# A change to a kernel

A Trainium2 kernel in Tile for eight cores. Each change is traced through the code before it is run; then its result is given, and at the end why.

## The inputs

From the reference program:

~~~python
kernel_name = 'mk_flamingo_gated_d1_seqx_r4_4de3cc'
~~~

The reference program's inputs, by name, type and shape, before any split over the cores:

~~~text
x: bfloat16 [16, 256, 512]
ctx_2048: bfloat16 [16, 256, 512]
g_xattn: bfloat16 [1]
g_ffn: bfloat16 [1]
L0_xattn_Wh: bfloat16 [4, 128, 128]
L0_xattn_wg_w: bfloat16 [512, 512]
L0_xattn_wo_w: bfloat16 [512, 512]
L0_xattn_gn_gamma: bfloat16 [512]
L0_xattn_gn_beta: bfloat16 [512]
L0_ffn_gate_w: bfloat16 [8, 512]
L0_ffn_expert_gate: bfloat16 [8, 352, 512]
L0_ffn_expert_up: bfloat16 [8, 352, 512]
L0_ffn_expert_down: bfloat16 [8, 512, 352]
L0_ffn_shared_gate: bfloat16 [704, 512]
L0_ffn_shared_up: bfloat16 [704, 512]
L0_ffn_shared_down: bfloat16 [512, 704]
~~~

## The kernel

This version passes the check below.

~~~python
import numpy as np
import concourse.bass as bass
from concourse import mybir
F32 = mybir.dt.float32
BF = mybir.dt.bfloat16
ACT = mybir.ActivationFunctionType
OP = mybir.AluOpType
AX = ("core_a", "core_b", "hbm")
X = mybir.AxisListType.X
GROUPS = [list(range(8))]
C = 48
ET = mybir.EngineType
def input_shard_spec():
    return {"x": (None, AX, None)}
def _decay_table():
    H, S = 4, 256
    gam = 1.0 - 2.0 ** (-5.0 - np.arange(H, dtype=np.float64))
    idx = np.arange(S, dtype=np.float64)
    expo = idx[None, :] - idx[:, None]
    D = np.where(expo[None] <= 0, gam[:, None, None] ** np.minimum(expo, 0)[None], 0.0)
    D = D / np.sqrt(D.sum(axis=-1))[:, None, :] / np.sqrt(128.0)
    t = D.reshape(H, 8, 32, 2, 128).transpose(1, 4, 0, 3, 2)
    return np.ascontiguousarray(t.reshape(8, 128, H * 2 * 32)).astype(np.float32)
def _consts():
    c = np.zeros((128, 128 * 3 + C), np.float32)
    c[:, 0:128] = np.eye(128)
    c[:, 128:256] = np.triu(np.ones((128, 128)), 1)
    c[:, 256:384] = 1.0
    c[:, 384:] = np.arange(C)[None, :]
    return c
def kernel(tc, ins, outs):
    nc = tc.nc
    out = outs[0]
    x = ins["x"].rearrange("b s d -> (b s) d")
    ctx = ins["ctx_2048"].rearrange("b s d -> (b s) d")
    eg = ins["L0_ffn_expert_gate"].rearrange("e i h -> (e i) h")
    eu = ins["L0_ffn_expert_up"].rearrange("e i h -> (e i) h")
    ed = ins["L0_ffn_expert_down"].rearrange("e h i -> (e h) i")
    table = nc.inline_tensor(_decay_table(), name="decay_table")
    consts_d = nc.inline_tensor(_consts(), name="small_consts")
    pid = nc.gpsimd.partition_id()
    with tc.sbuf_pool(name="cst", bufs=1) as cst, tc.sbuf_pool(name="wts", bufs=1) as wts, \
            tc.sbuf_pool(name="pha", bufs=1) as pa, tc.psum_pool(name="ps", bufs=2) as ps:
        cons = cst.tile([128, 384 + C], BF, name="cons")
        ident, tri, ones, iota = cons[:, 0:128], cons[:, 128:256], cons[:, 256:384], cons[:, 384:384 + C]
        g2b = cst.tile([128, 2], BF, name="g2b")
        tg = cst.tile([128, 2], F32, name="tg")
        gnv = cst.tile([8, 128], BF, name="gnv")
        gb = cst.tile([128, 8], F32, name="gb")
        gamf, betf = gb[:, 0:4], gb[:, 4:8]
        ones512 = cst.tile([128, 128], BF, name="ones512")
        nc.vector.memset(ones512[:], 1.0 / 512)
        mhalf = cst.tile([128, 4], F32, name="mhalf")
        gw = cst.tile([8, 512], BF, name="gw")
        gwT = cst.tile([128, 4, 8], BF, name="gwT")
        x1 = cst.tile([128, 4, 512], F32, name="x1")
        hT = cst.tile([128, 4, 512], BF, name="hT")
        wgT_p = [wts.tile([128, 4, 704], BF, name=f"wge{e}") for e in range(4)]
        wuT_p = [wts.tile([128, 4, 704], BF, name=f"wue{e}") for e in range(4)]
        wdT_p = [wts.tile([128, 3, 1024], BF, name=f"wde{e}") for e in range(4)]
        wgT_e = [wgT_p[e // 2][:, :, (e % 2) * 352:(e % 2 + 1) * 352] for e in range(8)]
        wuT_e = [wuT_p[e // 2][:, :, (e % 2) * 352:(e % 2 + 1) * 352] for e in range(8)]
        wdT_e = [wdT_p[e // 2][:, :, (e % 2) * 512:(e % 2 + 1) * 512] for e in range(8)]
        wgT_s = wts.tile([128, 4, 704], BF, name="wgs")
        wuT_s = wts.tile([128, 4, 704], BF, name="wus")
        wdT_s = wts.tile([128, 6, 512], BF, name="wds")
        def mi(dt=F32, shape=(128, 512)):
            return ps.tile(list(shape), dt, name="mi", tag="mi", bufs=2)
        xs = pa.tile([128, 4, 512], BF, name="xs")
        Wh = pa.tile([128, 4, 128], BF, name="Wh")
        wg = pa.tile([128, 4, 512], BF, name="wg", tag="wg")
        wo = pa.tile([128, 4, 512], BF, name="wo")
        mask = pa.tile([128, 256], F32, name="mask")
        V = pa.tile([128, 32, 512], BF, name="V", tag="V")
        pct_cm = tc.sbuf_pool(name="pct", bufs=1)
        pct = pct_cm.__enter__()
        pieces = [2, 4, 4, 4, 2]
        cT, owner = [], []
        for i, n in enumerate(pieces):
            t = pct.tile([128, 4, n * 256], BF, name=f"cT{i}")
            cT.append(t)
            owner += [(t, k * 256) for k in range(n)]
        def load_ct(i):
            r0 = sum(pieces[:i]) * 256
            nc.sync.dma_start_transpose(out=cT[i][:], in_=ctx[r0:r0 + pieces[i] * 256, :])
        nc.sync.dma_start(out=xs[:, 0:2, :], in_=x[0:256, :].rearrange("(j p) d -> p j d", p=128))
        nc.sync.dma_start(out=xs[:, 2:4, :], in_=x[256:512, :].rearrange("(j p) d -> p j d", p=128))
        nc.gpsimd.dma_start(out=cons[:], in_=consts_d[:, :])
        nc.sync.dma_start(out=Wh[:], in_=ins["L0_xattn_Wh"].rearrange("h d e -> d h e"))
        load_ct(0)
        nc.gpsimd.dma_start(out=mask[:], in_=table[bass.ds(pid, 1), :, :].rearrange("o p f -> (o p) f"))
        load_ct(1)
        nc.sync.dma_start(out=wg[:], in_=ins["L0_xattn_wg_w"].rearrange("(k p) j -> p k j", p=128))
        load_ct(2)
        load_ct(3)
        load_ct(4)
        nc.sync.dma_start(out=wo[:], in_=ins["L0_xattn_wo_w"].rearrange("(k p) j -> p k j", p=128))
        nc.sync.dma_start_transpose(out=wgT_s[:], in_=ins["L0_ffn_shared_gate"][:, :])
        nc.sync.dma_start_transpose(out=wuT_s[:], in_=ins["L0_ffn_shared_up"][:, :])
        nc.sync.dma_start_transpose(out=wdT_s[:, 0:5, :], in_=ins["L0_ffn_shared_down"][:, 0:640])
        nc.sync.dma_start_transpose(out=wdT_s[:, 5:6, :], in_=ins["L0_ffn_shared_down"][:, 576:704])
        for e in range(4):
            nc.sync.dma_start_transpose(out=wgT_p[e][:], in_=eg[e * 704:(e + 1) * 704, :])
            nc.sync.dma_start_transpose(out=wuT_p[e][:], in_=eu[e * 704:(e + 1) * 704, :])
            nc.sync.dma_start_transpose(out=wdT_p[e][:, 0:2, :], in_=ed[e * 1024:(e + 1) * 1024, 0:256])
            nc.sync.dma_start_transpose(out=wdT_p[e][:, 2:3, :], in_=ed[e * 1024:(e + 1) * 1024, 224:352])
        sched = tc.manual_schedule(engines={ET.PE, ET.DVE, ET.Activation, ET.Pool})
        sched.__enter__()
        warm = cst.tile([128, 1], F32, name="warm")
        nc.vector.memset(warm[:], 0.0)
        nc.scalar.activation(warm[:], warm[:], ACT.Silu)
        nc.scalar.dma_start(out=gnv[0:4, :], in_=ins["L0_xattn_gn_gamma"].rearrange("(k p) -> k p", p=128))
        nc.scalar.dma_start(out=gnv[4:8, :], in_=ins["L0_xattn_gn_beta"].rearrange("(k p) -> k p", p=128))
        nc.scalar.dma_start(out=gw[:], in_=ins["L0_ffn_gate_w"][:, :])
        nc.scalar.dma_start(out=g2b[:, 0:1], in_=ins["g_xattn"].rearrange("(o n) -> o n", o=1).to_broadcast([128, 1]))
        nc.scalar.dma_start(out=g2b[:, 1:2], in_=ins["g_ffn"].rearrange("(o n) -> o n", o=1).to_broadcast([128, 1]))
        nc.vector.memset(mhalf[:], -0.5)
        nc.vector.memset(ones512[:], 1.0 / 512)
        AT = pa.tile([128, 8, 32], BF, name="AT")
        sc = ps.tile([128, 8, 32], F32, name="sc", tag="y", bufs=1)
        def scores(b):
            t, bo = owner[b]
            for h in range(4):
                for tt in range(2):
                    nc.tensor.matmul(sc[:, h * 2 + tt, :], lhsT=t[:, h, bo + tt * 128: bo + tt * 128 + 128],
                                     rhs=qT[:, h, b * 32:(b + 1) * 32], start=(b == 0 and h == 0 and tt == 0), stop=(b == 15),
                                     skip_group_check=True)
        def values(b, act=False):
            t, bo = owner[b]
            for tt in range(2):
                vp = ps.tile([128, 512], F32, name="vp", tag="vg", bufs=3)
                for h in range(4):
                    nc.tensor.matmul(vp[:, h * 128:(h + 1) * 128], lhsT=t[:, h, bo + tt * 128: bo + tt * 128 + 128],
                                     rhs=Wh[:, h, :], start=True, stop=True)
                (nc.vector.tensor_copy if tt and not act else nc.scalar.copy)(V[:, b * 2 + tt, :], vp[:])
        xl = pa.tile([128, 4, 512], BF, name="xl", tag="xlw")
        xlT = pa.tile([128, 4, 512], BF, name="xlT", tag="xlT")
        st = pa.tile([128, 4, 6], F32, name="st")
        mv = pa.tile([128, 4, 2], F32, name="mv")
        rs = pa.tile([128, 4], F32, name="rs")
        whT = pa.tile([128, 4, 128], BF, name="whT")
        Mh = pa.tile([128, 4, 128], BF, name="Mh")
        qT = pa.tile([128, 4, 512], BF, name="qT", tag="qT")
        tp = mi(BF)
        for h in range(4):
            nc.tensor.transpose(tp[:, h * 128:(h + 1) * 128], Wh[:, h, :], ident)
        nc.scalar.copy(whT[:].rearrange("p h e -> p (h e)"), tp[:])
        mp = mi()
        for h in range(4):
            nc.tensor.matmul(mp[:, h * 128:(h + 1) * 128], lhsT=whT[:, h, :], rhs=whT[:, h, :], start=True, stop=True)
        nc.scalar.copy(Mh[:].rearrange("p h e -> p (h e)"), mp[:])
        for j in range(4):
            nc.vector.bn_stats(st[:, j, :], xs[:, j, :])
            nc.vector.bn_aggr(mv[:, j, :], st[:, j, :])
            if j % 2:
                js = slice(j - 1, j + 1)
                nc.vector.tensor_scalar(rs[:, js], mv[:, js, 1], 1e-5, None, OP.add)
                nc.gpsimd.tensor_tensor(rs[:, js], rs[:, js], mhalf[:, js], OP.pow)
        for j in range(4):
            nc.vector.tensor_scalar(xl[:, j, :], xs[:, j, :], mv[:, j, 0:1], rs[:, j:j + 1], OP.subtract, OP.mult)
        values(0)
        for h in range(4):
            tp = mi(BF)
            for j in range(4):
                nc.tensor.transpose(tp[:, j * 128:(j + 1) * 128], xl[:, j, h * 128:(h + 1) * 128], ident)
            (nc.vector.tensor_copy if h % 2 else nc.scalar.copy)(xlT[:, h, :], tp[:])
        values(1)
        for h in range(4):
            qp = mi()
            nc.tensor.matmul(qp[:], lhsT=Mh[:, h, :], rhs=xlT[:, h, :], start=True, stop=True)
            (nc.vector.tensor_copy if h % 2 else nc.scalar.copy)(qT[:, h, :], qp[:])
        for b in range(2, 8):
            values(b)
            scores(b - 2)
        nc.scalar.activation(tg[:], g2b[:], ACT.Tanh)
        scores(6)
        scores(7)
        tp = mi(BF, (128, 40))
        nc.tensor.transpose(tp[:, 0:8], gnv[:], cons[0:8, 0:8])
        for k in range(4):
            nc.tensor.transpose(tp[:, 8 + k * 8:16 + k * 8], gw[:, k * 128:(k + 1) * 128], cons[0:8, 0:8])
        nc.vector.tensor_copy(gb[:], tp[:, 0:8])
        nc.vector.tensor_copy(gwT[:].rearrange("p k e -> p (k e)"), tp[:, 8:40])
        wT = pa.tile([128, 4, 512], BF, name="wT", tag="xlw")
        bW = pa.tile([128, 4, 512], BF, name="bW")
        def gate_w(j):
            wp = mi()
            for k in range(4):
                nc.tensor.matmul(wp[:], lhsT=wg[:, k, j * 128:(j + 1) * 128], rhs=xlT[:, k, :], start=(k == 0), stop=(k == 3))
            wr = pa.tile([128, 512], BF, name="wr", bufs=2)
            nc.scalar.activation(wr[:], wp[:], ACT.Relu)
            return wr
        def gate_scale(j, wr):
            nc.vector.tensor_scalar(wT[:, j, :], wr[:], gamf[:, j:j + 1], None, OP.mult)
            nc.vector.tensor_scalar(bW[:, j, :], wr[:], betf[:, j:j + 1], None, OP.mult)
        gate_scale(0, gate_w(0))
        scores(8)
        scores(9)
        gate_scale(1, gate_w(1))
        for b in range(10, 14):
            scores(b)
        wr2 = gate_w(2)
        wr3 = gate_w(3)
        scores(14)
        scores(15)
        am = pa.tile([128, 256], F32, name="am")
        nc.vector.tensor_tensor(am[:], sc[:].rearrange("p a s -> p (a s)"), mask[:], OP.mult)
        nc.vector.scalar_tensor_tensor(am[:], am[:], -1.0, am[:], OP.mult, OP.max)
        nc.vector.tensor_scalar(AT[:].rearrange("p a s -> p (a s)"), am[:], 1.0, None, OP.max)
        gate_scale(2, wr2)
        gate_scale(3, wr3)
        values(8, True)
        values(9, True)
        base = x1
        def base_mm(j):
            bp = mi() if j < 2 else ps.tile([128, 512], F32, name="bp", tag="oa", bufs=2)
            for k in range(4):
                nc.tensor.matmul(bp[:], lhsT=bW[:, k, j * 128:(j + 1) * 128], rhs=wo[:, k, :], start=(k == 0), stop=(k == 3))
            return bp
        def base_st(j, bp):
            nc.vector.scalar_tensor_tensor(base[:, j, :], bp[:], tg[:, 0:1], xs[:, j, :], OP.mult, OP.add)
        def base_of(j):
            base_st(j, base_mm(j))
        oso = [pa.tile([128, 2, 4, 256], BF, name="oso", tag="qT"), pa.tile([128, 2, 4, 256], BF, name="oso1")]
        def attend(hf):
            Os = oso[hf][:, 0, :, :]
            for hp in range(2):
                oT = ps.tile([128, 2, 256], F32, name="oT", tag="oa", bufs=2)
                for hi in range(2):
                    h = hp * 2 + hi
                    for b in range(8):
                        for tt in range(2):
                            nc.tensor.matmul(oT[:, hi, b * 32:(b + 1) * 32], lhsT=V[:, (hf * 8 + b) * 2 + tt, h * 128:(h + 1) * 128],
                                             rhs=AT[:, h * 2 + tt, :], start=(tt == 0), stop=(tt == 1))
                (nc.vector.tensor_copy if hp and not hf else nc.scalar.copy)(Os[:, hp * 2:hp * 2 + 2, :], oT[:])
        G2 = pa.tile([128, 2, 4, 256], BF, name="G2", tag="wg")
        def center(hf):
            Os, Oq = oso[hf][:, 0, :, :], oso[hf][:, 1, :, :]
            mu = mi(F32, (128, 256))
            for h in range(4):
                nc.tensor.matmul(mu[:], lhsT=ones512[:], rhs=Os[:, h, :], start=(h == 0), stop=(h == 3))
            for hp in range(2):
                hs = slice(hp * 2, hp * 2 + 2)
                nc.vector.tensor_tensor(Os[:, hs, :], Os[:, hs, :], mu[:].rearrange("p (o t) -> p o t", o=1).to_broadcast([128, 2, 256]), OP.subtract)
                nc.scalar.activation(Oq[:, hs, :], Os[:, hs, :], ACT.Square, scale=1.0 / 64.0)
        def center_g(hf):
            cs = slice(hf * 256, hf * 256 + 256)
            for hp in range(2):
                hs = slice(hp * 2, hp * 2 + 2)
                nc.vector.tensor_tensor(G2[:, hf, hs, :], oso[hf][:, 0, hs, :], wT[:, hs, cs], OP.mult)
        gst = [pa.tile([128, 3, 2], F32, name=f"gst{i}") for i in range(2)]
        rs2 = [pa.tile([128, 2], F32, name=f"rs2{i}") for i in range(2)]
        st2 = [pa.tile([128, 2, 6], F32, name=f"st2{i}") for i in range(2)]
        mv2 = [pa.tile([128, 2, 2], F32, name=f"mv2{i}") for i in range(2)]
        def stats(hf):
            Oq = oso[hf][:, 1, :, :]
            sp = mi(F32, (128, 2))
            for j in range(2):
                for h in range(4):
                    nc.tensor.matmul(sp[:, j:j + 1], lhsT=Oq[:, h, j * 128:(j + 1) * 128], rhs=ones[:, 0:1],
                                     start=(h == 0), stop=(h == 3))
            g = gst[hf]
            nc.vector.tensor_scalar(g[:, 0, :], sp[:], 4096.0 / 512, 1e-3, OP.mult, OP.add)
            nc.gpsimd.tensor_tensor(g[:, 1, :], g[:, 0, :], mhalf[:, 0:2], OP.pow)
        def project(hf, j):
            p1 = mi() if hf else ps.tile([128, 512], F32, name="p1", tag="vg", bufs=3)
            for k in range(4):
                nc.tensor.matmul(p1[:], lhsT=G2[:, hf, k, j * 128:(j + 1) * 128], rhs=wo[:, k, :], start=(k == 0), stop=(k == 3))
            return p1
        def residual(hf, j, p1):
            jj = hf * 2 + j
            if j == 0:
                nc.vector.tensor_scalar(gst[hf][:, 2, :], gst[hf][:, 1, :], tg[:, 0:1], None, OP.mult)
            nc.vector.scalar_tensor_tensor(x1[:, jj, :], p1[:], gst[hf][:, 2, j:j + 1], base[:, jj, :], OP.mult, OP.add)
            nc.vector.bn_stats(st2[hf][:, j, :], x1[:, jj, :])
            nc.vector.bn_aggr(mv2[hf][:, j, :], st2[hf][:, j, :])
            nc.vector.tensor_scalar(rs2[hf][:, j:j + 1], mv2[hf][:, j, 1:2], 1e-5, None, OP.add)
            nc.gpsimd.tensor_tensor(rs2[hf][:, j:j + 1], rs2[hf][:, j:j + 1], mhalf[:, 0:1], OP.pow)
        attend(0)
        values(10, True)
        center(0)
        center_g(0)
        base_of(0)
        stats(0)
        p1 = [project(0, 0)]
        bp1 = base_mm(1)
        p1.append(project(0, 1))
        values(11, True)
        values(12, True)
        hh = pa.tile([128, 4, 512], BF, name="hh", tag="xlT")
        def norm2(hf, j):
            jj = hf * 2 + j
            nc.vector.tensor_scalar(hh[:, jj, :], x1[:, jj, :], mv2[hf][:, j, 0:1], rs2[hf][:, j:j + 1], OP.subtract, OP.mult)
        def transpose_hh(hf, j):
            jj = hf * 2 + j
            tp = mi(BF)
            for h in range(4):
                nc.tensor.transpose(tp[:, h * 128:(h + 1) * 128], hh[:, jj, h * 128:(h + 1) * 128], ident)
            nc.vector.tensor_copy(hT[:, :, jj * 128:(jj + 1) * 128], tp[:].rearrange("p (h t) -> p h t", h=4))
        residual(0, 0, p1[0])
        base_st(1, bp1)
        residual(0, 1, p1[1])
        b2 = base_mm(2)
        norm2(0, 0)
        transpose_hh(0, 0)
        values(13, True)
        b3 = base_mm(3)
        norm2(0, 1)
        values(14, True)
        values(15, True)
        transpose_hh(0, 1)
        base_st(2, b2)
        base_st(3, b3)
        pct_cm.__exit__(None, None, None)
        with tc.sbuf_pool(name="pm", bufs=1) as pm:
            cwb = pm.tile([128, 4, 8], BF, name="cwb")
            Ph = [pa.tile([128, 2, 8, C], BF, name="Ph", tag="bW"), None]
            sl = pm.tile([128, 2, 8], F32, name="sl")
            fullest = pm.tile([1, 3], F32, name="fullest")
            fullest_i = pm.tile([1, 1], mybir.dt.int32, name="fullest_i")
            S = {}
            rt = {}
            bc = lambda a: a.to_broadcast([128, 2, 8])
            def logits_mm(hf):
                j0 = hf * 2
                lp = mi(F32, (128, 2, 8))
                for j in range(2):
                    for k in range(4):
                        nc.tensor.matmul(lp[:, j, :], lhsT=hT[:, k, (j0 + j) * 128:(j0 + j + 1) * 128], rhs=gwT[:, k, :], start=(k == 0), stop=(k == 3))
                r = pm.tile([128, 6, 2, 8], F32, name="r", bufs=2)
                lg, tt_, ee, sel, posm, m8 = (r[:, i, :, :] for i in range(6))
                selb = pm.tile([128, 2, 8], BF, name="selb", bufs=2)
                rt[hf] = (lg, tt_, ee, sel, posm, m8, selb)
                nc.vector.tensor_copy(lg, lp[:])
                for j in range(2):
                    nc.vector.max(m8[:, j, :], lg[:, j, :])
                nc.vector.tensor_tensor(sel, lg, bc(m8[:, :, 1:2]), OP.is_ge)
                nc.vector.tensor_copy(selb[:], sel)
                nc.vector.tensor_tensor(lg, lg, bc(m8[:, :, 0:1]), OP.subtract)
                nc.scalar.activation(tt_, lg, ACT.Tanh, scale=0.5)
                nc.vector.tensor_scalar(posm, sel, -1024.0, 1024.0, OP.mult, OP.add)
            def slots(hf):
                lg, tt_, ee, sel, posm, m8, selb = rt[hf]
                pp = mi(F32, (128, 3, 8))
                nc.tensor.matmul(pp[:, 0, :], lhsT=tri, rhs=selb[:, 0, :], start=True, stop=True)
                nc.tensor.matmul(pp[:, 1, :], lhsT=ones, rhs=selb[:, 0, :], start=True, stop=False)
                nc.tensor.matmul(pp[:, 1, :], lhsT=tri, rhs=selb[:, 1, :], start=False, stop=True)
                for j in range(2):
                    nc.tensor.matmul(pp[:, 2, :], lhsT=ones, rhs=selb[:, j, :], start=(j == 0), stop=(j == 1))
                nc.vector.tensor_tensor(posm, posm, pp[:, 0:2, :], OP.add)
                nc.vector.tensor_reduce(fullest[0:1, hf:hf + 1], pp[0:1, 2, :], axis=X, op=OP.max)
                if hf:
                    nc.vector.tensor_tensor(fullest[0:1, 2:3], fullest[0:1, 0:1], fullest[0:1, 1:2], OP.max)
                    nc.vector.tensor_copy(fullest_i[0:1, :], fullest[0:1, 2:3])
            def one_hot(hf, i):
                posm = rt[hf][4]
                j, e0 = i % 2, i // 2 * 4
                nc.vector.tensor_tensor(Ph[hf][:, j, e0:e0 + 4, :], posm[:, j, e0:e0 + 4].rearrange("p (e o) -> p e o", o=1).to_broadcast([128, 4, C]),
                                        iota.rearrange("p (o c) -> p o c", o=1).to_broadcast([128, 4, C]), OP.is_equal)
            def weights(hf):
                lg, tt_, ee, sel, posm, m8, selb = rt[hf]
                ss = pm.tile([128, 2, 2], F32, name="ss", bufs=2)
                nc.vector.tensor_scalar(ee, tt_, -1.0, 1.0, OP.mult, OP.add)
                nc.vector.tensor_scalar(tt_, tt_, 1.0, None, OP.add)
                nc.vector.reciprocal(ee, ee)
                nc.vector.tensor_tensor(ee, ee, tt_, OP.mult)
                nc.vector.reduce_sum(ss[:, :, 0], ee, axis=X)
                nc.vector.tensor_tensor(ee, ee, sel, OP.mult)
                nc.vector.reduce_sum(ss[:, :, 1], ee, axis=X)
                nc.vector.scalar_tensor_tensor(ss[:, :, 1], ss[:, :, 0], 1e-20, ss[:, :, 1], OP.mult, OP.add)
                nc.vector.reciprocal(ss[:, :, 1], ss[:, :, 1])
                nc.vector.tensor_tensor(cwb[:, hf * 2:hf * 2 + 2, :], ee, bc(ss[:, :, 1:2]), OP.mult)
            def slot_weights(hf):
                wsl = mi(F32, (128, 8))
                for e in range(8):
                    for j in range(2):
                        nc.tensor.matmul(wsl[0:C, e:e + 1], lhsT=Ph[hf][:, j, e, :], rhs=cwb[:, hf * 2 + j, e:e + 1], start=(j == 0), stop=(j == 1))
                nc.vector.tensor_copy(sl[0:C, hf, :], wsl[0:C, :])
            def scatter_mat(hf, q):
                s4 = pm.tile([128, 4, 256], BF, name="S", bufs=4)
                tp = mi(BF, (128, 4, 256))
                for e in range(4):
                    for j in range(2):
                        nc.tensor.transpose(tp[0:C, e, j * 128:(j + 1) * 128], Ph[hf][:, j, q * 4 + e, :], ident)
                nc.scalar.copy(s4[0:C, :, :], tp[0:C, :, :])
                S[hf, q] = s4
            ob = [pm.tile([128, 2, 512], BF, name=f"ob{i}") for i in range(2)]
            ev = pa.tile([128, 2, 8, 1024], BF, name="ev", tag="V")
            acc = {}
            I0S = [0, 128, 256, 384, 512, 576]
            def shared_m(a, m, hf, c0, n):
                gu = ps.tile([128, 512], F32, name="gu", tag="vg", bufs=3)
                for half, w in ((0, wgT_s), (1, wuT_s)):
                    for k in range(4):
                        nc.tensor.matmul(gu[:, half * 256 + c0:half * 256 + c0 + n], lhsT=w[:, k, I0S[m]:I0S[m] + 128],
                                         rhs=hT[:, k, hf * 256 + c0:hf * 256 + c0 + n], start=(k == 0), stop=(k == 3))
                s = pm.tile([128, 256], BF, name="s", bufs=2)
                nc.scalar.activation(s[:, 0:n], gu[:, c0:c0 + n], ACT.Silu)
                nc.vector.tensor_tensor(a[:, m, c0:c0 + n], s[:, 0:n], gu[:, 256 + c0:256 + c0 + n], OP.mult)
            def shared_down(a, j, dst, start, stop):
                for m in range(6):
                    n = 64 if m == 4 else 128
                    nc.tensor.matmul(dst[:], lhsT=a[0:n, m, j * 128:(j + 1) * 128], rhs=wdT_s[0:n, m, :], start=start and m == 0, stop=stop and m == 5)
            def new_acc(hf):
                acc[hf] = [ps.tile([128, 512], F32, name="acc", tag="oa", bufs=2) for _ in range(2)]
            def leftovers():
                cwo = pm.tile([128, 4, 8], F32, name="cwo")
                for hf in range(2):
                    sel, posm = rt[hf][3], rt[hf][4]
                    o = cwo[:, hf * 2:hf * 2 + 2, :]
                    nc.vector.scalar_tensor_tensor(o, posm, float(C), sel, OP.is_ge, OP.mult)
                    nc.vector.tensor_tensor(o, o, cwb[:, hf * 2:hf * 2 + 2, :], OP.mult)
                    nc.vector.tensor_scalar(o, o, tg[:, 1:2], None, OP.mult)
                for e in range(8):
                    for hf in range(2):
                        a = pm.tile([128, 6, 256], BF, name="a", bufs=2)
                        for m, i0 in enumerate([0, 128, 224]):
                            gu = ps.tile([128, 512], F32, name="gu", tag="vg", bufs=3)
                            for half, w in ((0, wgT_e[e]), (1, wuT_e[e])):
                                for k in range(4):
                                    nc.tensor.matmul(gu[:, half * 256:(half + 1) * 256], lhsT=w[:, k, i0:i0 + 128],
                                                     rhs=hT[:, k, hf * 256:(hf + 1) * 256], start=(k == 0), stop=(k == 3))
                            s = pm.tile([128, 256], BF, name="s", bufs=2)
                            nc.scalar.activation(s[:], gu[:, 0:256], ACT.Silu)
                            nc.vector.tensor_tensor(a[:, m, :], s[:], gu[:, 256:512], OP.mult)
                        for j in range(2):
                            yp = mi()
                            for m in range(3):
                                n = 96 if m == 1 else 128
                                nc.tensor.matmul(yp[:], lhsT=a[0:n, m, j * 128:(j + 1) * 128], rhs=wdT_e[e][0:n, m, :], start=(m == 0), stop=(m == 2))
                            jj = hf * 2 + j
                            nc.vector.scalar_tensor_tensor(x1[:, jj, :], yp[:], cwo[:, jj, e:e + 1], x1[:, jj, :], OP.mult, OP.add)
            xes, gus, aes, yes = {}, {}, {}, {}
            def r_gather(hf, e):
                xp = mi(F32, (128, 4 * C))
                for c in range(4):
                    for j in range(2):
                        nc.tensor.matmul(xp[:, c * C:(c + 1) * C], lhsT=hh[:, hf * 2 + j, c * 128:(c + 1) * 128],
                                         rhs=Ph[hf][:, j, e, :], start=(j == 0), stop=(j == 1))
                xe = pm.tile([128, 4, C], BF, name="xe", bufs=2)
                nc.vector.tensor_copy(xe[:].rearrange("p c n -> p (c n)"), xp[:])
                xes[hf, e] = xe
            def r_gateup(hf, e):
                xe = xes.pop((hf, e))
                gp, up = (ps.tile([128, 3 * C], F32, name="gu", tag="vg", bufs=3) for _ in range(2))
                s = pm.tile([128, 3 * C], BF, name="se", bufs=2)
                ae = pm.tile([128, 3 * C], BF, name="ae", bufs=2)
                for p_, w in ((gp, wgT_e[e]), (up, wuT_e[e])):
                    for m, i0 in enumerate([0, 128, 224]):
                        for k in range(4):
                            nc.tensor.matmul(p_[:, m * C:(m + 1) * C], lhsT=w[:, k, i0:i0 + 128], rhs=xe[:, k, :], start=(k == 0), stop=(k == 3))
                    if p_ is gp:
                        nc.scalar.activation(s[:], gp[:], ACT.Silu)
                nc.vector.tensor_tensor(ae[:], s[:], up[:], OP.mult)
                aes[hf, e] = ae
            def r_down(hf, e):
                ae = aes.pop((hf, e))
                yp = ps.tile([128, 512], F32, name="yp", tag="y", bufs=1)
                for m in range(3):
                    n = 96 if m == 1 else 128
                    nc.tensor.matmul(yp[0:C, :], lhsT=ae[0:n, m * C:(m + 1) * C], rhs=wdT_e[e][0:n, m, :], start=(m == 0), stop=(m == 2))
                ye = pm.tile([128, 512], BF, name="ye", bufs=2)
                nc.scalar.activation(ye[0:C, :], yp[0:C, :], ACT.Copy, scale=sl[0:C, hf, e:e + 1])
                yes[hf, e] = ye
            def r_scatter(hf, e, start, stop):
                ye = yes.pop((hf, e))
                for j in range(2):
                    nc.tensor.matmul(acc[hf][j][:], lhsT=S[hf, e // 4][0:C, e % 4, j * 128:(j + 1) * 128], rhs=ye[0:C, :],
                                     start=start, stop=stop)
            def finish_tile(hf, j):
                nc.vector.scalar_tensor_tensor(ob[hf][:, j, :], acc[hf][j][:], tg[:, 1:2], x1[:, hf * 2 + j, :], OP.mult, OP.add)
            def emit(cc, hf):
                inc = cc.remote_dma_broadcast_einops(ev[:, hf, :, :], ob[hf][:].rearrange("p j d -> p (j d)"),
                                                     remote_sem=cc.sems[hf], repeat="R p f -> S p R f")
                cc.wait_inc(cc.sems[hf], inc, acquire=[ev[:, hf, :, :]])
                for j in range(2):
                    for b4 in range(4):
                        b = (hf * 2 + j) * 4 + b4
                        nc.sync.dma_start(out=out[b, :, :].rearrange("(r s) d -> s r d", r=8),
                                          in_=ev[b4 * 32:(b4 + 1) * 32, hf, :, j * 512:(j + 1) * 512])
            logits_mm(0)
            a0 = pm.tile([128, 6, 256], BF, name="a", bufs=2)
            shared_m(a0, 0, 0, 0, 256)
            slots(0)
            for m in range(1, 5):
                shared_m(a0, m, 0, 0, 256)
                one_hot(0, m - 1)
            shared_m(a0, 5, 0, 0, 256)
            weights(0)
            attend(1)
            r_gather(0, 0)
            new_acc(0)
            shared_down(a0, 0, acc[0][0], True, False)
            r_gather(0, 1)
            center(1)
            shared_down(a0, 1, acc[0][1], True, False)
            slot_weights(0)
            scatter_mat(0, 0)
            r_gateup(0, 0)
            scatter_mat(0, 1)
            center_g(1)
            Ph[1] = pm.tile([128, 2, 8, C], BF, name="P1", tag="P")
            seq = [(hf, e) for hf in range(2) for e in range(8)]
            n = len(seq)
            for i in range(n + 1):
                if i + 2 < n:
                    r_gather(*seq[i + 2])
                if i + 1 < n:
                    r_gateup(*seq[i + 1])
                if i < n:
                    r_down(*seq[i])
                if i >= 1:
                    hf, e = seq[i - 1]
                    if (hf, e) == (1, 0):
                        new_acc(1)
                    r_scatter(hf, e, start=(hf == 1 and e == 0), stop=(hf == 0 and e == 7))
                    if (hf, e) == (0, 7):
                        for j in range(2):
                            finish_tile(0, j)
                        emit(cc, 0)
                if i == 0:
                    stats(1)
                    residual(1, 0, project(1, 0))
                elif i == 1:
                    residual(1, 1, project(1, 1))
                    norm2(1, 0)
                elif i == 2:
                    norm2(1, 1)
                    transpose_hh(1, 0)
                elif i == 3:
                    transpose_hh(1, 1)
                    logits_mm(1)
                elif i == 4:
                    cc_cm = tc.collective(replica_groups=GROUPS, shared_outs=[ev[:]], sems=2)
                    cc = cc_cm.__enter__()
                    slots(1)
                    for q in range(2):
                        one_hot(1, q)
                elif i == 5:
                    for q in range(2, 4):
                        one_hot(1, q)
                    weights(1)
                elif i == 6:
                    most = nc.values_load(fullest_i[0:1, 0:1], engines=[ET.PE, ET.DVE, ET.Activation], min_val=0, max_val=256)
                    with tc.If(most > C):
                        leftovers()
                    slot_weights(1)
                    scatter_mat(1, 0)
                elif i == 7:
                    scatter_mat(1, 1)
            a1 = pm.tile([128, 6, 256], BF, name="a", bufs=2)
            for j in range(2):
                for m in range(6):
                    shared_m(a1, m, 1, j * 128, 128)
                if j:
                    shared_down(a1, 0, acc[1][0], False, True)
                    finish_tile(1, 0)
            shared_down(a1, 1, acc[1][1], False, True)
            finish_tile(1, 1)
            emit(cc, 1)
            cc_cm.__exit__(None, None, None)
            sched.__exit__(None, None, None)
~~~

## The check

Each version is built for the chip and then run in the instruction-level simulator with its race detector on. The run must end, and the outputs must be finite and agree with the reference within bounds. A version can fail by a data race, a semaphore race, a deadlock, NaN or inf, wrong values, a read of memory that it has not written, or a refusal by the build. The simulator fills memory that was never written with NaN and refuses most reads of bytes that still belong to an earlier tile. Tile gives a tile its slot at its first write; tiles of one tag take their slots in the order in which the code first writes them, while other ready work may be reordered; a deadlock over slots is found when the kernel is built.

## Change 1, to the kernel above

~~~diff
--- before.py
+++ after.py
@@ -55,12 +55,10 @@
         gwT = cst.tile([128, 4, 8], BF, name="gwT")
         x1 = cst.tile([128, 4, 512], F32, name="x1")
         hT = cst.tile([128, 4, 512], BF, name="hT")
-        wgT_p = [wts.tile([128, 4, 704], BF, name=f"wge{e}") for e in range(4)]
-        wuT_p = [wts.tile([128, 4, 704], BF, name=f"wue{e}") for e in range(4)]
-        wdT_p = [wts.tile([128, 3, 1024], BF, name=f"wde{e}") for e in range(4)]
-        wgT_e = [wgT_p[e // 2][:, :, (e % 2) * 352:(e % 2 + 1) * 352] for e in range(8)]
-        wuT_e = [wuT_p[e // 2][:, :, (e % 2) * 352:(e % 2 + 1) * 352] for e in range(8)]
-        wdT_e = [wdT_p[e // 2][:, :, (e % 2) * 512:(e % 2 + 1) * 512] for e in range(8)]
+        wgT_a = wts.tile([128, 4, 8 * 352], BF, name="wge")
+        wuT_a = wts.tile([128, 4, 8 * 352], BF, name="wue")
+        wdT_a = wts.tile([128, 3, 8 * 512], BF, name="wde")
+        wgT_e, wuT_e, wdT_e = ([w[:, :, e * n:(e + 1) * n] for e in range(8)] for w, n in ((wgT_a, 352), (wuT_a, 352), (wdT_a, 512)))
         wgT_s = wts.tile([128, 4, 704], BF, name="wgs")
         wuT_s = wts.tile([128, 4, 704], BF, name="wus")
         wdT_s = wts.tile([128, 6, 512], BF, name="wds")
@@ -100,10 +98,10 @@
         nc.sync.dma_start_transpose(out=wdT_s[:, 0:5, :], in_=ins["L0_ffn_shared_down"][:, 0:640])
         nc.sync.dma_start_transpose(out=wdT_s[:, 5:6, :], in_=ins["L0_ffn_shared_down"][:, 576:704])
         for e in range(4):
-            nc.sync.dma_start_transpose(out=wgT_p[e][:], in_=eg[e * 704:(e + 1) * 704, :])
-            nc.sync.dma_start_transpose(out=wuT_p[e][:], in_=eu[e * 704:(e + 1) * 704, :])
-            nc.sync.dma_start_transpose(out=wdT_p[e][:, 0:2, :], in_=ed[e * 1024:(e + 1) * 1024, 0:256])
-            nc.sync.dma_start_transpose(out=wdT_p[e][:, 2:3, :], in_=ed[e * 1024:(e + 1) * 1024, 224:352])
+            nc.sync.dma_start_transpose(out=wgT_a[:, :, e * 704:(e + 1) * 704], in_=eg[e * 704:(e + 1) * 704, :])
+            nc.sync.dma_start_transpose(out=wuT_a[:, :, e * 704:(e + 1) * 704], in_=eu[e * 704:(e + 1) * 704, :])
+            nc.sync.dma_start_transpose(out=wdT_a[:, 0:2, e * 1024:(e + 1) * 1024], in_=ed[e * 1024:(e + 1) * 1024, 0:256])
+            nc.sync.dma_start_transpose(out=wdT_a[:, 2:3, e * 1024:(e + 1) * 1024], in_=ed[e * 1024:(e + 1) * 1024, 224:352])
         sched = tc.manual_schedule(engines={ET.PE, ET.DVE, ET.Activation, ET.Pool})
         sched.__enter__()
         warm = cst.tile([128, 1], F32, name="warm")
@@ -411,25 +409,23 @@
                     nc.vector.scalar_tensor_tensor(o, posm, float(C), sel, OP.is_ge, OP.mult)
                     nc.vector.tensor_tensor(o, o, cwb[:, hf * 2:hf * 2 + 2, :], OP.mult)
                     nc.vector.tensor_scalar(o, o, tg[:, 1:2], None, OP.mult)
-                for e in range(8):
-                    for hf in range(2):
-                        a = pm.tile([128, 6, 256], BF, name="a", bufs=2)
-                        for m, i0 in enumerate([0, 128, 224]):
-                            gu = ps.tile([128, 512], F32, name="gu", tag="vg", bufs=3)
-                            for half, w in ((0, wgT_e[e]), (1, wuT_e[e])):
-                                for k in range(4):
-                                    nc.tensor.matmul(gu[:, half * 256:(half + 1) * 256], lhsT=w[:, k, i0:i0 + 128],
-                                                     rhs=hT[:, k, hf * 256:(hf + 1) * 256], start=(k == 0), stop=(k == 3))
-                            s = pm.tile([128, 256], BF, name="s", bufs=2)
-                            nc.scalar.activation(s[:], gu[:, 0:256], ACT.Silu)
-                            nc.vector.tensor_tensor(a[:, m, :], s[:], gu[:, 256:512], OP.mult)
-                        for j in range(2):
-                            yp = mi()
-                            for m in range(3):
-                                n = 96 if m == 1 else 128
-                                nc.tensor.matmul(yp[:], lhsT=a[0:n, m, j * 128:(j + 1) * 128], rhs=wdT_e[e][0:n, m, :], start=(m == 0), stop=(m == 2))
-                            jj = hf * 2 + j
-                            nc.vector.scalar_tensor_tensor(x1[:, jj, :], yp[:], cwo[:, jj, e:e + 1], x1[:, jj, :], OP.mult, OP.add)
+                with tc.For_i(0, 8) as e:
+                    a = pm.tile([128, 3, 512], BF, name="a", bufs=2)
+                    s = pa.tile([128, 4, 512], BF, name="s_all", tag="qT")
+                    for m, i0 in enumerate([0, 128, 224]):
+                        gp, up = (ps.tile([128, 512], F32, name="gu", tag="vg", bufs=3) for _ in range(2))
+                        for p_, w in ((gp, wgT_a), (up, wuT_a)):
+                            for k in range(4):
+                                nc.tensor.matmul(p_[:], lhsT=w[:, k, bass.ds(e * 352 + i0, 128)], rhs=hT[:, k, :], start=(k == 0), stop=(k == 3))
+                        nc.scalar.activation(s[:, m, :], gp[:], ACT.Silu)
+                        nc.vector.tensor_tensor(a[:, m, :], s[:, m, :], up[:], OP.mult)
+                    for jj in range(4):
+                        yp = mi()
+                        for m in range(3):
+                            n = 96 if m == 1 else 128
+                            nc.tensor.matmul(yp[:], lhsT=a[0:n, m, jj * 128:(jj + 1) * 128], rhs=wdT_a[0:n, m, bass.ds(e * 512, 512)],
+                                             start=(m == 0), stop=(m == 2))
+                        nc.vector.scalar_tensor_tensor(x1[:, jj, :], yp[:], cwo[:, jj, bass.ds(e, 1)], x1[:, jj, :], OP.mult, OP.add)
             xes, gus, aes, yes = {}, {}, {}, {}
             def r_gather(hf, e):
                 xp = mi(F32, (128, 4 * C))
@@ -541,7 +537,7 @@
                         one_hot(1, q)
                     weights(1)
                 elif i == 6:
-                    most = nc.values_load(fullest_i[0:1, 0:1], engines=[ET.PE, ET.DVE, ET.Activation], min_val=0, max_val=256)
+                    most = nc.values_load(fullest_i[0:1, 0:1], min_val=0, max_val=256)
                     with tc.If(most > C):
                         leftovers()
                     slot_weights(1)
~~~

### Trace

**Step 1: the hunks in order.**
- Weight tiles: four tiles each of `wgT_p`, `wuT_p`, `wdT_p` become `wgT_a` [128,4,2816], `wuT_a` [128,4,2816], `wdT_a` [128,3,4096]. `wgT_e` and its two companions become views of these.
- Loads: the sixteen `dma_start_transpose` calls now write column ranges of the large tiles.
- `leftovers`: the unrolled e and hf loops become `tc.For_i(0, 8)`. The touched buffers are tag "a" (pm), a new tile `s_all` on tag "qT" (pa), tag "vg", tag "mi", and `x1`. Register offsets index `wgT_a`, `wuT_a`, `wdT_a`, `cwo`.
- `values_load`: the `engines=` list is dropped.

**Step 2: do the views name the same bytes?**
Before, expert e was tile e//2, columns (e%2)*352 onward. Now it is columns e*352 onward, and the pair load fills e*704 to (e+1)*704. For e=0 the range is 0..351, from pair 0. For e=5 it is 1760..2111; pair 2 fills 1408..2111, its second half. For e=7 it is 2464..2815, from pair 3. For the down weights, e=5 is 2560..3071 and pair 2 fills 2048..3071. Plane 2 is filled by the second down transpose from columns 224:352. The generator unpacks three lists, each built with its own `w` and `n` while that item is consumed. The names agree.

**Step 3: are the new transpose destinations legal?**
The Trainium skill's DMA page asks for SBUF, a 2-byte dtype and 32-byte alignment. Column starts are e*1408 bytes, which is 44*32*e, and e*2048 bytes. Plane steps are 5632 = 176*32 bytes and 8192 bytes. Dim 0 still carries the partitions. The planes are now separated by a gap; no printed line shows whether the builder cares, and the listed constraints do not forbid it. All transposes remain on `nc.sync`, a single stream, so the corruption case for two streams is not opened.

**Step 4: space.**
Gate: 4*4*704*2 = 22528 bytes before, 4*2816*2 = 22528 after. Down: 4*3*1024*2 = 24576, and 3*4096*2 = 24576. Tag "a": 6*256 = 1536 elements, and 3*512 = 1536. `s_all` is 4096 bytes; the "qT" tag already holds 4096-byte tiles. There is no growth. PSUM stays at mi 2, vg 3, oa 2, y 1: eight banks.

**Step 5: is the branch reached?**
Each half has 256 tokens, and `sel` marks values not below the second maximum, so at least 512 selections fall on 8 experts. The fullest expert has at least 64, and C is 48. `most > C` is therefore true, and the loop really executes. Its contents matter.

**Step 6: the "qT" slot.**
Is an earlier holder alive when `s_all` is first written? The holders are `qT` (last read in `scores(15)`), then `oso[0]`. The latter is read in `center_g(0)` and `stats(0)`, both issued before `attend(1)`. `oso[1]` has its own name "oso1". So at i=6 the slot can be released with no wait on anything later. Only planes 0..2 of `s_all` are written, and only those are read.

**Step 7: tags inside the body.**
`a0` is last read by `shared_down(a0, 1, ...)`, before the main loop, so "a" has free slots, and `a1` comes after the branch. For "vg", m=0 takes two banks, m=1 takes the third and reuses the first, which the Silu read frees. m=2 takes the next two, after their readers. Each `gp` has its Silu and each `up` its multiply before a later slot is needed. At i=6, `r_gateup(0,7)` has both its PSUM tiles consumed by the Silu and by `ae`. `yp` alternates over two "mi" banks, each read by the `x1` update. `acc[0]` holds both "oa" banks, which the body never requests. No circular wait appears.

**Step 8: trips by hand.**
e=0, m=0: lhsT columns 0..127, K=128, rhs `hT[:, k, :]` with 512 columns, exactly one bank of fp32. Four matmuls use start at k=0 and stop at k=3. The `gp` and `up` groups lie in separate banks.
e=3, m=1: columns 1056+128 = 1184..1311. Rows 0:96 of plane 1 give inner units 128..223, and plane 2 gives 224..351, so units are counted once.
e=7, m=2: 2464+224+128 = 2816, exactly the edge. Down: 3584+512 = 4096, the edge again.
`cwo[:, jj, bass.ds(e, 1)]` is [128,1] at plane jj, e at most 7. Its fp32 elements give 4-byte starts, and bf16 weight offsets are even bytes. The DVE multiply takes `s` from SBUF and `up` from PSUM, a single PSUM tensor. The accumulation into `x1` takes `yp` from PSUM and `x1` from SBUF.

**Step 9: operands written before the loop.**
`hT` columns 256..511 come from `transpose_hh(1, 0)` and `(1, 1)` at i=2 and 3. `cwb` for half 1 comes from `weights(1)` at i=5. `x1[:, 2:4]` comes from `residual(1, ...)` at i=0 and 1. `cwo` is written in full, both halves, before `For_i`. Each token still adds its experts in the order 0..7 in fp32, so rounding barely changes. `finish_tile(0, j)` reads `x1` at i=8, after the branch.

**Step 10: control flow.**
The back edge is an all-engine barrier with semaphore resets. Would an engine outside the branch miss it? With the old list, Pool and SP would not have held `most`. The call now names no engines, and all of them need the value. `fullest_i` is written by `nc.vector.tensor_copy` in `slots(1)` at i=4, before the load. Its wait reaches no later instruction of SP or Pool.

**Step 11: the open collective.**
`cc_cm.__enter__()` runs at i=4, so the loop lies between it and `emit(cc, 0)`. Can a reset clear a peer's increment of `cc.sems[0]`? That semaphore is reserved by `sems=2`, separately from the body, and nothing in the body uses it. The barrier waits on local engines; `cc.wait_inc` follows the branch, so no core holds a peer inside a cyclic wait. How the builder treats ready signals across a loop is in no printed line; this remains the open risk. `manual_schedule` around `For_i` is likewise not shown.

**Step 12: weighing.**
No definite fault was found. The riskiest new access is `wgT_a` through `bass.ds(e * 352 + i0, 128)`, closed by the loads into `wgT_a[:, :, e * 704:(e + 1) * 704]` and the edge at 2816. The residual risks are a builder refusal of a loop in this place or of a register-held scalar operand, then a semaphore problem with the open collective. The forecast is a pass.

Verdict before the run: it passes the check (chance of passing: 66 in 100).

### Result

The version passed the check.

## Why change 1 passed

A near version deadlocked:

~~~text
concourse.bass_interp.DeadlockException: Deadlock detected!
Tile ye_1582 (needed by I-1551, BassTileConditionalBlock from kernel.py::541) is waiting for a slot of tag 'ye' (without tag= or offset=, a tile's tag is its name) of pool 'pm' (bufs=2); only 1 of that tag's slots is held (by ye_1533), but this control-flow block can't start until as many are free as its body uses.
If the tiles on a line above must be live at the same time, raise bufs= for their tag or give some of them another tag.
Core 0, ins I-1632, InstMatmult from kernel.py::375 deadlocked waiting for instruction I-1551, BassTileConditionalBlock from kernel.py::541 to start in instruction I-1632
[cut]
~~~

From that version to this one:

~~~diff
--- before.py
+++ after.py
@@ -412,4 +412,5 @@
                 with tc.For_i(0, 8) as e:
                     a = pm.tile([128, 3, 512], BF, name="a", bufs=2)
+                    s = pa.tile([128, 4, 512], BF, name="s_all", tag="qT")
                     for m, i0 in enumerate([0, 128, 224]):
                         gp, up = (ps.tile([128, 512], F32, name="gu", tag="vg", bufs=3) for _ in range(2))
@@ -417,7 +418,6 @@
                             for k in range(4):
                                 nc.tensor.matmul(p_[:], lhsT=w[:, k, bass.ds(e * 352 + i0, 128)], rhs=hT[:, k, :], start=(k == 0), stop=(k == 3))
-                        s = pm.tile([128, 512], BF, name="ye", bufs=2)
-                        nc.scalar.activation(s[:], gp[:], ACT.Silu)
-                        nc.vector.tensor_tensor(a[:, m, :], s[:], up[:], OP.mult)
+                        nc.scalar.activation(s[:, m, :], gp[:], ACT.Silu)
+                        nc.vector.tensor_tensor(a[:, m, :], s[:, m, :], up[:], OP.mult)
                     for jj in range(4):
                         yp = mi()
~~~

The easiest place to break was the scratch tile of the loop in `leftovers()`. The message gives the rule as it applies to tag "ye": this control-flow block starts only when as many of that tag's slots are free as its body uses, here at most the two of `bufs=2`.

The near version wrote Silu output into `s = pm.tile([128, 512], BF, name="ye", bufs=2)`, three tiles per trip, so the block wanted both "ye" slots. The branch sits at i=6. By then `r_down(0, 6)` has written its `ye`, and `r_scatter(0, 6)` comes at i=7, after the block. That tile is `ye_1533`, the one the message names as held: `r_scatter(0, 5)`, which frees the tile before it, is written ahead of the block. I-1632 is not the scatter. By the diff's line numbers, kernel.py::541 is `with tc.If(most > C):` and kernel.py::375 is the matmul of `slot_weights`, called right after the block, and the scatter stands behind it in the order of the code. The slot waits for the scatter, the scatter for the block, the block for the slot.

The passing line `s = pa.tile([128, 4, 512], BF, name="s_all", tag="qT")` removes that demand. The previous holder, `oso[0]`, is last read in `center_g(0)` and `stats(0)`, both before the branch. The body's other scratch tags also have no reader after it: `a0` ends with `shared_down(a0, 1, ...)`, and the "vg" and "mi" tiles of i=6 are consumed by instructions written before the block. The live `ye`, the two `acc[0]` tiles and their tags are not requested.

The trace in hindsight. Step 6 decided it: every reader of the "qT" holder precedes the branch. Step 7 checked slots inside the body, and found "a", "vg" and "mi" free of later readers, but never stated that the block needs its slots free at its start, nor noticed the `ye` still live there. Step 10 is false: "Its wait reaches no later instruction of SP or Pool". The step itself has all engines needing the value, and the `nc.sync` stores of `emit(cc, 0)` follow at i=8. Step 10's engine set and step 11's "reserved by `sems=2`, separately from the body" rested on lines not printed. The pass settles, for the build and simulator, the register-held scalar, the split-plane transposes, the loop under `manual_schedule` and the open collective; the chip was not run.

To carry over. When a loop or branch body in Tile gets a scratch tile on an existing tag, count the slots the body uses and check that no tile holding one of them is read after the block.
